# DLRM tower: weight loading moved to the SP queue, new staging places for the third pair-weight chunk and W_top2, and a reordered start on ScalarE and VectorE

A Trainium2 kernel in raw Bass, reviewed for correctness before it was run.

## The reference

~~~python
import numpy as np
import jax
import jax.numpy as jnp
def _softmax(x, axis=-1):
    return jax.nn.softmax(x, axis=axis)
def _gelu(x):
    return jax.nn.gelu(x, approximate=True)
def _silu(x):
    return jax.nn.silu(x)
def _sigmoid(x):
    return jax.nn.sigmoid(x)
def _layernorm(x, axis=-1, eps=1e-05):
    m = jnp.mean(x, axis=axis, keepdims=True)
    v = jnp.var(x, axis=axis, keepdims=True)
    return (x - m) / jnp.sqrt(v + eps)
def _scatter_add(tgt, idx, src, axis=0):
    return tgt.at[idx].add(src)
def _segment_sum(src, seg, n):
    return jax.ops.segment_sum(src, seg, n)
kernel_name = 'mk_dlrm_tower_d1_rec_r8_a15af1'
def setup_inputs(seed: int=0):
    np.random.seed(seed)
    _w = jnp.asarray
    def _rec_inputs():
        import jax
        import jax.numpy as jnp
        _tk = jax.random.key(seed)
        ids = jnp.stack([jax.random.randint(jax.random.fold_in(_tk, 200 + f), (2048,), 0, v, jnp.int32) for f, v in enumerate([1250, 1000, 1250, 1000, 12500, 12500, 12500, 12500, 125000, 12500, 1250, 1000, 12500, 1250, 1000, 12500, 12500, 12500, 1000, 1000, 1000, 1000, 1000, 1000, 1000, 1000])], axis=1)
        tbl_0 = 0.05 * jax.random.normal(jax.random.fold_in(_tk, 500 + 0), (1250, 128), jnp.float32)
        tbl_1 = 0.05 * jax.random.normal(jax.random.fold_in(_tk, 500 + 1), (1000, 128), jnp.float32)
        tbl_2 = 0.05 * jax.random.normal(jax.random.fold_in(_tk, 500 + 2), (1250, 128), jnp.float32)
        tbl_3 = 0.05 * jax.random.normal(jax.random.fold_in(_tk, 500 + 3), (1000, 128), jnp.float32)
        tbl_4 = 0.05 * jax.random.normal(jax.random.fold_in(_tk, 500 + 4), (12500, 128), jnp.float32)
        tbl_5 = 0.05 * jax.random.normal(jax.random.fold_in(_tk, 500 + 5), (12500, 128), jnp.float32)
        tbl_6 = 0.05 * jax.random.normal(jax.random.fold_in(_tk, 500 + 6), (12500, 128), jnp.float32)
        tbl_7 = 0.05 * jax.random.normal(jax.random.fold_in(_tk, 500 + 7), (12500, 128), jnp.float32)
        tbl_8 = 0.05 * jax.random.normal(jax.random.fold_in(_tk, 500 + 8), (125000, 128), jnp.float32)
        tbl_9 = 0.05 * jax.random.normal(jax.random.fold_in(_tk, 500 + 9), (12500, 128), jnp.float32)
        tbl_10 = 0.05 * jax.random.normal(jax.random.fold_in(_tk, 500 + 10), (1250, 128), jnp.float32)
        tbl_11 = 0.05 * jax.random.normal(jax.random.fold_in(_tk, 500 + 11), (1000, 128), jnp.float32)
        tbl_12 = 0.05 * jax.random.normal(jax.random.fold_in(_tk, 500 + 12), (12500, 128), jnp.float32)
        tbl_13 = 0.05 * jax.random.normal(jax.random.fold_in(_tk, 500 + 13), (1250, 128), jnp.float32)
        tbl_14 = 0.05 * jax.random.normal(jax.random.fold_in(_tk, 500 + 14), (1000, 128), jnp.float32)
        tbl_15 = 0.05 * jax.random.normal(jax.random.fold_in(_tk, 500 + 15), (12500, 128), jnp.float32)
        tbl_16 = 0.05 * jax.random.normal(jax.random.fold_in(_tk, 500 + 16), (12500, 128), jnp.float32)
        tbl_17 = 0.05 * jax.random.normal(jax.random.fold_in(_tk, 500 + 17), (12500, 128), jnp.float32)
        tbl_18 = 0.05 * jax.random.normal(jax.random.fold_in(_tk, 500 + 18), (1000, 128), jnp.float32)
        tbl_19 = 0.05 * jax.random.normal(jax.random.fold_in(_tk, 500 + 19), (1000, 128), jnp.float32)
        tbl_20 = 0.05 * jax.random.normal(jax.random.fold_in(_tk, 500 + 20), (1000, 128), jnp.float32)
        tbl_21 = 0.05 * jax.random.normal(jax.random.fold_in(_tk, 500 + 21), (1000, 128), jnp.float32)
        tbl_22 = 0.05 * jax.random.normal(jax.random.fold_in(_tk, 500 + 22), (1000, 128), jnp.float32)
        tbl_23 = 0.05 * jax.random.normal(jax.random.fold_in(_tk, 500 + 23), (1000, 128), jnp.float32)
        tbl_24 = 0.05 * jax.random.normal(jax.random.fold_in(_tk, 500 + 24), (1000, 128), jnp.float32)
        tbl_25 = 0.05 * jax.random.normal(jax.random.fold_in(_tk, 500 + 25), (1000, 128), jnp.float32)
        _rk = jax.random.fold_in(_tk, 7)
        r_dense_features = -0.000520686 + 1.00062 * jax.random.normal(jax.random.fold_in(_rk, 101), (2048, 128), jnp.float32)
        W_top1 = 0.0405887 * jax.random.normal(jax.random.fold_in(_tk, 801), (607, 512), jnp.float32)
        W_top2 = 0.0441942 * jax.random.normal(jax.random.fold_in(_tk, 802), (512, 256), jnp.float32)
        W_top3 = 0.0625 * jax.random.normal(jax.random.fold_in(_tk, 803), (256, 1), jnp.float32)
        b_top1 = jnp.zeros((512,), jnp.float32)
        b_top2 = jnp.zeros((256,), jnp.float32)
        return (r_dense_features, ids, tbl_0, tbl_1, tbl_2, tbl_3, tbl_4, tbl_5, tbl_6, tbl_7, tbl_8, tbl_9, tbl_10, tbl_11, tbl_12, tbl_13, tbl_14, tbl_15, tbl_16, tbl_17, tbl_18, tbl_19, tbl_20, tbl_21, tbl_22, tbl_23, tbl_24, tbl_25, W_top1, b_top1, W_top2, b_top2, W_top3)
    r_dense_features, ids, tbl_0, tbl_1, tbl_2, tbl_3, tbl_4, tbl_5, tbl_6, tbl_7, tbl_8, tbl_9, tbl_10, tbl_11, tbl_12, tbl_13, tbl_14, tbl_15, tbl_16, tbl_17, tbl_18, tbl_19, tbl_20, tbl_21, tbl_22, tbl_23, tbl_24, tbl_25, W_top1, b_top1, W_top2, b_top2, W_top3 = _rec_inputs()
    def _L0_rec_setup():
        import jax, jax.numpy as jnp
        import numpy as np
        B, F, D = (2048, 26, 128)
        key = jax.random.key(seed)
        k1, k2 = jax.random.split(key)
        dense_features = jax.random.normal(k1, (B, D), dtype=jnp.float32)
        sparse_values = jax.random.normal(k2, (B, F, D), dtype=jnp.float32)
        return {'dense_features': dense_features, 'sparse_values': sparse_values}
    _L0_rec_all = _L0_rec_setup()
    _L0_rec_in = {k: v for k, v in _L0_rec_all.items() if k in ()}
    del _L0_rec_all
    return {'r_dense_features': r_dense_features, 'ids': ids, 'tbl_0': tbl_0, 'tbl_1': tbl_1, 'tbl_2': tbl_2, 'tbl_3': tbl_3, 'tbl_4': tbl_4, 'tbl_5': tbl_5, 'tbl_6': tbl_6, 'tbl_7': tbl_7, 'tbl_8': tbl_8, 'tbl_9': tbl_9, 'tbl_10': tbl_10, 'tbl_11': tbl_11, 'tbl_12': tbl_12, 'tbl_13': tbl_13, 'tbl_14': tbl_14, 'tbl_15': tbl_15, 'tbl_16': tbl_16, 'tbl_17': tbl_17, 'tbl_18': tbl_18, 'tbl_19': tbl_19, 'tbl_20': tbl_20, 'tbl_21': tbl_21, 'tbl_22': tbl_22, 'tbl_23': tbl_23, 'tbl_24': tbl_24, 'tbl_25': tbl_25, 'W_top1': W_top1, 'b_top1': b_top1, 'W_top2': W_top2, 'b_top2': b_top2, 'W_top3': W_top3}
def reference(r_dense_features, ids, tbl_0, tbl_1, tbl_2, tbl_3, tbl_4, tbl_5, tbl_6, tbl_7, tbl_8, tbl_9, tbl_10, tbl_11, tbl_12, tbl_13, tbl_14, tbl_15, tbl_16, tbl_17, tbl_18, tbl_19, tbl_20, tbl_21, tbl_22, tbl_23, tbl_24, tbl_25, W_top1, b_top1, W_top2, b_top2, W_top3):
    import jax
    import jax.numpy as jnp
    def _L0_rec_ref(dense_features, sparse_values):
        import jax, jax.numpy as jnp
        import numpy as np
        B, F, D = (2048, 26, 128)
        sd = jnp.einsum('bfd,bd->bf', sparse_values, dense_features)
        ss = jnp.einsum('bfd,bgd->bfg', sparse_values, sparse_values)
        iu, ju = jnp.triu_indices(F, k=1)
        pairs = ss[:, iu, ju]
        return jnp.concatenate([dense_features, sd, pairs], axis=1)
    e = jnp.stack([tbl_0[ids[:, 0]], tbl_1[ids[:, 1]], tbl_2[ids[:, 2]], tbl_3[ids[:, 3]], tbl_4[ids[:, 4]], tbl_5[ids[:, 5]], tbl_6[ids[:, 6]], tbl_7[ids[:, 7]], tbl_8[ids[:, 8]], tbl_9[ids[:, 9]], tbl_10[ids[:, 10]], tbl_11[ids[:, 11]], tbl_12[ids[:, 12]], tbl_13[ids[:, 13]], tbl_14[ids[:, 14]], tbl_15[ids[:, 15]], tbl_16[ids[:, 16]], tbl_17[ids[:, 17]], tbl_18[ids[:, 18]], tbl_19[ids[:, 19]], tbl_20[ids[:, 20]], tbl_21[ids[:, 21]], tbl_22[ids[:, 22]], tbl_23[ids[:, 23]], tbl_24[ids[:, 24]], tbl_25[ids[:, 25]]], axis=1)
    z = _L0_rec_ref(r_dense_features, e)
    z = z.reshape(z.shape[0], -1)
    h = jnp.concatenate([z, r_dense_features], axis=1)
    h = jnp.maximum(h @ W_top1 + b_top1, 0.0)
    h = jnp.maximum(h @ W_top2 + b_top2, 0.0)
    y = h @ W_top3
    return y
_drawn_inputs = setup_inputs
def setup_inputs(seed=0):
    import zlib
    import numpy as np
    out = dict(_drawn_inputs(seed))
    spreads = {'b_top1': (0.0, 0.1), 'b_top2': (0.0, 0.1)}
    factors = {}
    for name, (base, spread) in spreads.items():
        noise = np.random.default_rng([zlib.crc32(name.encode()), seed]).standard_normal(out[name].shape)
        drawn = base * np.exp(spread * noise) if base else spread * noise
        out[name] = jnp.asarray(drawn.astype(out[name].dtype))
    for name, factor in factors.items():
        out[name] = (out[name] * factor).astype(out[name].dtype)
    return out
~~~

## The kernel before

This version passed the check below.

~~~python
from contextlib import ExitStack
import concourse.bass as bass
from concourse import mybir
ALU = mybir.AluOpType
ACT = mybir.ActivationFunctionType
F32 = mybir.dt.float32
F32R = mybir.dt.float32r
I32 = mybir.dt.int32
P = 128
U = 2
BS = U * P
NOH = 8
S = 4
K = P // S
PAD = 32
OH_BUFS = 3
RAWS = 3
TB = 3
BANK = 512
def last_use(n, per_block, buffers):
    if n >= buffers:
        return per_block + n - buffers + 1
    before = [m for m in range(per_block) if m % buffers == n % buffers]
    return before[-1] + 1
def build_dlrm_tower(nc, dense, ids, ids_t, tables, w1, b1, w2, b2, w3, out):
    B, D = dense.shape
    F = len(tables)
    TG = F - NOH
    NB = B // BS
    VOH = tables[TG].shape[0]
    NCH = 8
    CR = VOH // NCH
    NG = TG + 1
    GROUPS = [(g, min(g + 4, NG)) for g in range(0, NG, 4)]
    OGROUPS = [(g, min(g + 2, NOH)) for g in range(0, NOH, 2)]
    NGR, NOG = len(GROUPS), len(OGROUPS)
    TILE_GROUPS = U * NGR
    TURNS = TILE_GROUPS + NOG
    TURN_ORDER = [(0, 0), (0, 1), ("oh", 0)] + [(0, g) for g in range(2, NGR)]
    TURN_ORDER += [("oh", g) for g in range(1, NOG)] + [(1, g) for g in range(NGR)]
    turn_use = {what: n for n, what in enumerate(TURN_ORDER)}
    TURNED_0 = NGR + NOG
    NPAIR = (F + 1) * F // 2
    pair_at = [c * F - c * (c - 1) // 2 for c in range(F + 1)]
    CS = next(c for c in range(F) if NPAIR - pair_at[c] <= P)
    FA, FB = pair_at[CS], NPAIR - pair_at[CS]
    CHUNKS = [(0, FB), (FA, NPAIR), (FB, FA)]
    H1, H2 = w1.shape[1], w2.shape[1]
    N1, N2 = H1 // P, H2 // P
    SETS = BANK // PAD
    GB = K // SETS
    JGROUPS = [(j, min(j + 4, F - CS)) for j in range(0, F - CS, 4)]
    POSTS = len(JGROUPS) + 2
    assert D == P and NB * BS == B and CR * NCH == VOH and CR <= P and CS <= F - CS and FA - FB <= FB
    assert N1 * BS == NCH * D == 2 * H1 == N1 * H2
    assert all(t.shape[0] == VOH for t in tables[TG:])
    with ExitStack() as ctx:
        def sb(name, shape, dt=F32):
            return ctx.enter_context(nc.sbuf_tensor(name, shape, dt))
        def psum(name):
            return ctx.enter_context(nc.psum_tensor(name, [P, BANK], F32))
        def sem(name):
            return ctx.enter_context(nc.semaphore(name))
        ones = sb("ones", [P, P])
        ident = sb("ident", [P, P])
        row_of = sb("row_of", [P, NCH], I32)
        idx = [sb(f"idx{u}", [P, F], I32) for u in range(U)]
        rows = [sb(f"rows{u}", [P, NG, D]) for u in range(U)]
        ids_bc = sb("ids_bc", [P, NOH, BS], I32)
        onehot = [sb(f"onehot{i}", [P, NCH, BS], F32R) for i in range(OH_BUFS)]
        raw = [sb(f"raw{i}", [P, N1 * BS]) for i in range(2)]
        h1 = raw[0][:].rearrange("p (n j) -> p n j", j=BS)
        gram_flat = sb("gram", [P, (F - CS) * P])
        gram = gram_flat[:].rearrange("p (j c i) -> p j c i", c=2, i=U * K)
        tbl_raw = [x[:, 0:NCH * D].rearrange("p (c d) -> p c d", d=D) for x in (raw[0], raw[1], gram_flat)]
        w_dense, w_dense2 = raw[0][:, 0:H1], raw[0][:, H1:2 * H1]
        w_pair_01 = raw[1][0:FB, :].rearrange("p (q n) -> p q n", n=H1)
        w_pair_2 = raw[0][0:FA - FB, 0:H1]
        w2_raw = raw[1][:, 0:N1 * H2].rearrange("p (k n) -> p k n", n=H2)
        tbl_hi = [sb(f"tbl_hi{i}", [P, NCH, D], F32R) for i in range(NOH)]
        tbl_lo = [sb(f"tbl_lo{i}", [P, NCH, D], F32R) for i in range(NOH)]
        slot_flat = sb("slot_flat", [P, U, P * (F + 1) + PAD - F - 1])
        slot_t = slot_flat[:, :, 0:P * (F + 1)].rearrange("d u (j f) -> d u j f", f=F + 1)
        pairs = sb("pairs", [P, S, FA])
        pairs_hi = sb("pairs_hi", [FB, 3, BS], F32R)
        pairs_lo = sb("pairs_lo", [FB, 3, BS], F32R)
        dense_hi = sb("dense_hi", [P, BS], F32R)
        dense_lo = sb("dense_lo", [P, BS], F32R)
        h1_hi = sb("h1_hi", [P, N1, BS], F32R)
        h1_lo = sb("h1_lo", [P, N1, BS], F32R)
        h2 = sb("h2", [P, N2, BS])
        y_row = sb("y_row", [1, BS])
        w_dense_hi = sb("w_dense_hi", [P, H1], F32R)
        w_dense_lo = sb("w_dense_lo", [P, H1], F32R)
        w_pair_hi = sb("w_pair_hi", [FB, 3, H1], F32R)
        w_pair_lo = sb("w_pair_lo", [FB, 3, H1], F32R)
        w2_hi = sb("w2_hi", [P, N1, H2], F32R)
        w2_lo = sb("w2_lo", [P, N1, H2], F32R)
        w3_sb = sb("w3_sb", [P, N2])
        b1_sb = sb("b1_sb", [P, N1])
        b2_sb = sb("b2_sb", [P, N2])
        turn_bank = [psum(f"turn_bank{i}") for i in range(TB)]
        gram_bank = psum("gram_bank")
        post_bank = [psum(f"post_bank{i}") for i in range(2)]
        mlp_bank = [psum(f"mlp_bank{i}") for i in range(2)]
        idx_landed = [sem(f"idx_landed{u}") for u in range(U)]
        dense_landed = [sem(f"dense_landed{u}") for u in range(U)]
        rows_landed = [[sem(f"rows_landed{u}_{g}") for g in range(NGR)] for u in range(U)]
        ids_bc_landed = sem("ids_bc_landed")
        tbl_landed = [sem(f"tbl_landed{i}") for i in range(RAWS)]
        w1_landed = sem("w1_landed")
        w2_landed = sem("w2_landed")
        vectors_landed = sem("vectors_landed")
        out_stored = sem("out_stored")
        ones_made = sem("ones_made")
        consts_made = sem("consts_made")
        pads_made = sem("pads_made")
        w_dense_made = sem("w_dense_made")
        w_hi_made = sem("w_hi_made")
        w_lo_made = sem("w_lo_made")
        hi_made = sem("hi_made")
        lo_made = sem("lo_made")
        onehot_made = sem("onehot_made")
        turned = sem("turned")
        picked = sem("picked")
        turn_copied = sem("turn_copied")
        dense_hi_made = sem("dense_hi_made")
        dense_lo_made = sem("dense_lo_made")
        gram_made = sem("gram_made")
        gram_copied = sem("gram_copied")
        post_made = sem("post_made")
        post_copied = sem("post_copied")
        pairs_hi_made = sem("pairs_hi_made")
        l1_made = sem("l1_made")
        h1_made = sem("h1_made")
        h1_lo_made = sem("h1_lo_made")
        l2_made = sem("l2_made")
        h2_made = sem("h2_made")
        l3_made = sem("l3_made")
        y_made = sem("y_made")
        sp_passed = sem("sp_passed")
        pool_passed = sem("pool_passed")
        pe_passed = sem("pe_passed")
        block = ctx.enter_context(nc.Block())
        def load_table(engine, i):
            src = tables[TG + i].rearrange("(c p) d -> p c d", p=CR)
            engine.dma_start(tbl_raw[i % RAWS][0:CR], src).then_inc(tbl_landed[i % RAWS], 16)
        @block.sync
        def _(sp):
            def load_idx(b, u):
                sp.dma_start(idx[u][:], ids[bass.ds(b * BS + u * P, P), :]).then_inc(idx_landed[u], 16)
            def load_dense(b, u):
                sp.dma_start(rows[u][:, 0, :],
                             dense[bass.ds(b * BS + u * P, P), :]).then_inc(dense_landed[u], 16)
            def load_ids_bc(b):
                src = ids_t[TG:F, bass.ds(b * BS, BS)].partition_broadcast(P)
                sp.dma_start(ids_bc[:], src).then_inc(ids_bc_landed, 16)
            load_idx(0, 0)
            load_ids_bc(0)
            load_dense(0, 0)
            load_idx(0, 1)
            for i in range(2, NOH):
                if i >= RAWS:
                    sp.wait_ge(lo_made, i - RAWS + 1)
                load_table(sp, i)
            load_dense(0, 1)
            sp.dma_start(w3_sb[:], w3).then_inc(vectors_landed, 16)
            sp.dma_start(b1_sb[:], b1).then_inc(vectors_landed, 16)
            sp.dma_start(b2_sb[:], b2).then_inc(vectors_landed, 16)
            with sp.Fori(1, NB) as b:
                for u in range(U):
                    for g in range(NGR):
                        lo, hi = GROUPS[g]
                        sp.wait_ge(rows_landed[u][g], b * 16 * (hi - max(lo, 1)))
                        sp.sem_inc(sp_passed, 1)
                    load_idx(b, u)
                    sp.wait_ge(turned, (b - 1) * TILE_GROUPS + u * NGR + 1)
                    load_dense(b, u)
                    if u == 0:
                        sp.wait_ge(onehot_made, b * NOH)
                        load_ids_bc(b)
        @block.gpsimd
        def _(pool):
            nc.gpsimd.memset(ones[:], 1.0).then_inc(ones_made, 1)
            pool.wait_ge(ones_made, 1)
            nc.gpsimd.affine_select(out=ident[:], in_=ones[:], compare_op=ALU.is_equal, fill=0.0, base=0,
                                    pattern=[[-1, P]], channel_multiplier=1).then_inc(consts_made, 1)
            nc.gpsimd.iota(row_of[:], pattern=[[CR, NCH]], base=0, channel_multiplier=1).then_inc(consts_made, 1)
            def gather(b, first):
                for u in range(U):
                    pool.wait_ge(idx_landed[u], (b + 1) * 16)
                    for g, (lo, hi) in enumerate(GROUPS):
                        if not first:
                            pool.wait_ge(turned, (b - 1) * TILE_GROUPS + u * NGR + g + 1)
                            pool.sem_inc(pool_passed, 1)
                        for slot in range(max(lo, 1), hi):
                            t = slot - 1
                            nc.gpsimd.indirect_dma_start(
                                rows[u][:, slot, :], None, tables[t],
                                bass.IndirectOffsetOnAxis(ap=idx[u][:, t:t + 1], axis=0),
                            ).then_inc(rows_landed[u][g], 16)
            gather(0, True)
            with pool.Fori(1, NB) as b:
                gather(b, False)
        @block.tensor
        def _(pe):
            def turn_tile(b, u, first, groups=range(NGR)):
                for g in groups:
                    lo, hi = GROUPS[g]
                    n = turn_use[u, g]
                    if lo == 0:
                        pe.wait_ge(dense_landed[u], (b + 1) * 16)
                    pe.wait_ge(rows_landed[u][g], (b + 1) * 16 * (hi - max(lo, 1)))
                    if not first or n >= TB:
                        pe.wait_ge(turn_copied, (b - 1) * TURNS + last_use(n, TURNS, TB))
                    for slot in range(lo, hi):
                        j = slot - lo
                        mm = nc.tensor.transpose(turn_bank[n % TB][:, j * P:(j + 1) * P],
                                                 rows[u][:, slot, :], ident[:])
                    mm.then_inc(turned, 1)
            def pick(b, first, groups=range(NOG)):
                for g in groups:
                    lo, hi = OGROUPS[g]
                    n = turn_use["oh", g]
                    if not first or n >= TB:
                        pe.wait_ge(turn_copied, (b - 1) * TURNS + last_use(n, TURNS, TB))
                    for i in range(lo, hi):
                        pe.wait_ge(onehot_made, b * NOH + i + 1)
                        if first:
                            pe.wait_ge(lo_made, i + 1)
                        for c in range(NCH):
                            for part in (tbl_hi, tbl_lo):
                                mm = nc.tensor.matmul(
                                    turn_bank[n % TB][:, (i - lo) * BS:(i - lo + 1) * BS],
                                    part[i][0:CR, c, :], onehot[i % OH_BUFS][0:CR, c, :],
                                    start=(c == 0 and part is tbl_hi), stop=(c == NCH - 1 and part is tbl_lo))
                        mm.then_inc(picked, 1)
            def gram_tile(b, u, first, banks=range(GB)):
                pe.wait_ge(turn_copied, b * TURNS + (TURNS if u else TURNED_0))
                for h in banks:
                    if not first or u or h:
                        pe.wait_ge(gram_copied, (b * U + u) * GB + h)
                    for k in range(SETS):
                        for s in range(S):
                            at = s * K + h * SETS + k
                            mm = nc.tensor.matmul(gram_bank[s * PAD:(s + 1) * PAD, k * PAD:k * PAD + F],
                                                  slot_flat[:, u, at * (F + 1):at * (F + 1) + PAD],
                                                  slot_t[:, u, at, 0:F],
                                                  start=True, stop=True, tile_position=(0, s * PAD))
                    mm.then_inc(gram_made, 1)
            def turn_gram(b, first, groups=range(len(JGROUPS))):
                for n in groups:
                    lo, hi = JGROUPS[n]
                    if n == 0:
                        pe.wait_ge(gram_copied, (b + 1) * U * GB)
                    if not first or n >= 2:
                        pe.wait_ge(post_copied, (b - 1) * POSTS + last_use(n, POSTS, 2))
                        pe.sem_inc(pe_passed, 1)
                    for j in range(lo, hi):
                        mm = nc.tensor.transpose(post_bank[n % 2][:, (j - lo) * P:(j - lo + 1) * P],
                                                 gram_flat[:, j * P:(j + 1) * P], ident[:])
                    mm.then_inc(post_made, 1)
            def turn_pairs(b):
                n = len(JGROUPS)
                pe.wait_ge(post_copied, b * POSTS + n)
                pe.sem_inc(pe_passed, 1)
                for s in range(S):
                    mm = nc.tensor.transpose(post_bank[n % 2][0:FB, s * P:(s + 1) * P],
                                             pairs[:, s, 0:FB], ident[:])
                mm.then_inc(post_made, 1)
                for s in range(S):
                    at = s * U * K
                    mm = nc.tensor.transpose(post_bank[(n + 1) % 2][0:FA - FB, at:at + U * K],
                                             pairs[0:U * K, s, FB:FA], ident[0:U * K, 0:U * K])
                mm.then_inc(post_made, 1)
            def split_product(dst, w_hi, w_lo, x_hi, x_lo, start, stop):
                nc.tensor.matmul(dst, w_hi, x_hi, start=start, stop=False)
                nc.tensor.matmul(dst, w_hi, x_lo, start=False, stop=False)
                return nc.tensor.matmul(dst, w_lo, x_hi, start=False, stop=stop)
            def layer1(b, first):
                if first:
                    pe.wait_ge(w_lo_made, 4)
                    pe.wait_ge(vectors_landed, 3 * 16)
                pe.wait_ge(dense_lo_made, b + 1)
                pe.wait_ge(post_copied, (b + 1) * POSTS)
                for n in range(N1):
                    if not first and n == 0:
                        pe.wait_ge(h2_made, b * N2)
                    if not first and n == 2:
                        pe.wait_ge(y_made, b)
                    dst = mlp_bank[n // 2][:, (n % 2) * BS:(n % 2 + 1) * BS]
                    at = slice(n * P, (n + 1) * P)
                    split_product(dst, w_dense_hi[:, at], w_dense_lo[:, at], dense_hi[:], dense_lo[:], True, False)
                    for q, (lo, hi) in enumerate(CHUNKS):
                        mm = split_product(dst, w_pair_hi[0:hi - lo, q, at], w_pair_lo[0:hi - lo, q, at],
                                           pairs_hi[0:hi - lo, q, :], pairs_lo[0:hi - lo, q, :], False, q == 2)
                    if n % 2:
                        mm.then_inc(l1_made, 1)
            def layer2(b, parts=range(N2)):
                for m in parts:
                    for k in range(N1):
                        if m == 0:
                            pe.wait_ge(h1_lo_made, b * N1 + max(k, 1) + 1)
                        at = slice(m * P, (m + 1) * P)
                        mm = split_product(mlp_bank[0][:, m * BS:(m + 1) * BS], w2_hi[:, k, at], w2_lo[:, k, at],
                                           h1_hi[:, k, :], h1_lo[:, k, :], k == 0, k == N1 - 1)
                if m == N2 - 1:
                    mm.then_inc(l2_made, 1)
            def layer3(b):
                for k in range(N2):
                    pe.wait_ge(h2_made, b * N2 + k + 1)
                    mm = nc.tensor.matmul(mlp_bank[1][0:1, 0:BS], w3_sb[:, k:k + 1], h2[:, k, :],
                                          start=(k == 0), stop=(k == N2 - 1))
                mm.then_inc(l3_made, 1)
            pe.wait_ge(consts_made, 1)
            turn_tile(0, 0, True, range(0, 2))
            pick(0, True, range(0, 1))
            turn_tile(0, 0, True, range(2, NGR))
            pick(0, True, range(1, NOG))
            pe.wait_ge(pads_made, 1)
            gram_tile(0, 0, True)
            turn_tile(0, 1, True)
            gram_tile(0, 1, True, range(0, 1))
            def body(b, second):
                turn_tile(b, 0, False, range(0, 2))
                pick(b, False, range(0, 1))
                gram_tile(b - 1, 1, second, range(1, GB))
                turn_tile(b, 0, False, range(2, NGR))
                turn_gram(b - 1, second, range(0, 2))
                pick(b, False, range(1, 2))
                turn_gram(b - 1, second, range(2, len(JGROUPS)))
                pick(b, False, range(2, NOG))
                turn_pairs(b - 1)
                gram_tile(b, 0, False, range(0, 1))
                layer1(b - 1, second)
                gram_tile(b, 0, False, range(1, GB))
                turn_tile(b, 1, False, range(0, 2))
                layer2(b - 1, range(0, 1))
                turn_tile(b, 1, False, range(2, 3))
                layer2(b - 1, range(1, N2))
                turn_tile(b, 1, False, range(3, NGR))
                layer3(b - 1)
                gram_tile(b, 1, False, range(0, 1))
            body(1, True)
            with pe.Fori(2, NB) as b:
                body(b, False)
            gram_tile(NB - 1, 1, False, range(1, GB))
            turn_gram(NB - 1, False)
            turn_pairs(NB - 1)
            layer1(NB - 1, False)
            layer2(NB - 1)
            layer3(NB - 1)
        @block.scalar
        def _(act):
            def copy_tile(b, u, first, groups=range(NGR)):
                if not first and 0 in groups:
                    act.wait_ge(gram_made, ((b - 1) * U + u + 1) * GB)
                    act.wait_ge(dense_lo_made, b)
                for g in groups:
                    lo, hi = GROUPS[g]
                    n = turn_use[u, g]
                    act.wait_ge(turned, b * TILE_GROUPS + u * NGR + g + 1)
                    src = turn_bank[n % TB][:, 0:(hi - lo) * P].rearrange("d (f j) -> d j f", j=P)
                    nc.scalar.copy(slot_t[:, u, :, lo:hi], src).then_inc(turn_copied, 1)
            def copy_picked(b, first, groups):
                if not first and 0 in groups:
                    act.wait_ge(gram_made, b * U * GB)
                for g in groups:
                    lo, hi = OGROUPS[g]
                    n = turn_use["oh", g]
                    act.wait_ge(picked, b * NOH + hi)
                    dst = slot_t[:, :, :, NG + lo:NG + hi]
                    src = turn_bank[n % TB][:, 0:(hi - lo) * BS].rearrange("d (f u j) -> d u j f", u=U, j=P)
                    nc.scalar.copy(dst, src).then_inc(turn_copied, 1)
            def copy_dense(b, first):
                act.wait_ge(turn_copied, b * TURNS + turn_use[1, 0] + 1)
                if not first:
                    act.wait_ge(l1_made, b * (N1 // 2))
                src = slot_t[:, :, :, 0].rearrange("d u (s k) -> d s u k", s=S)
                dst = dense_hi[:].rearrange("d (s u k) -> d s u k", s=S, u=U)
                nc.scalar.copy(dst, src).then_inc(dense_hi_made, 1)
            def relu1(b):
                for n in range(N1):
                    if n % 2 == 0:
                        act.wait_ge(l1_made, b * (N1 // 2) + n // 2 + 1)
                    src = mlp_bank[n // 2][:, (n % 2) * BS:(n % 2 + 1) * BS]
                    nc.scalar.activation(h1[:, n, :], src, ACT.Relu, bias=b1_sb[:, n:n + 1])
                    nc.scalar.activation(h1_hi[:, n, :], src, ACT.Relu, bias=b1_sb[:, n:n + 1]).then_inc(h1_made, 1)
            def relu2(b):
                act.wait_ge(l2_made, b + 1)
                for m in range(N2):
                    nc.scalar.activation(h2[:, m, :], mlp_bank[0][:, m * BS:(m + 1) * BS],
                                         ACT.Relu, bias=b2_sb[:, m:m + 1]).then_inc(h2_made, 1)
            def store_y(b, first):
                act.wait_ge(l3_made, b + 1)
                if not first:
                    act.wait_ge(out_stored, b * 16)
                src = mlp_bank[1][0:1, 0:BS].rearrange("o (s u k) -> o s u k", s=S, u=U)
                dst = y_row[:].rearrange("o (u s k) -> o s u k", s=S, u=U)
                nc.scalar.copy(dst, src).then_inc(y_made, 1)
                act.wait_ge(y_made, b + 1)
                act.dma_start(out[bass.ds(b * BS, BS), :].rearrange("j o -> o j"), y_row[:]).then_inc(out_stored, 16)
            load_table(act, 0)
            load_table(act, 1)
            def split_table(i):
                act.wait_ge(tbl_landed[i % RAWS], (i // RAWS + 1) * 16)
                nc.scalar.copy(tbl_hi[i][0:CR], tbl_raw[i % RAWS][0:CR]).then_inc(hi_made, 1)
            split_table(0)
            split_table(1)
            split_table(2)
            copy_tile(0, 0, True, range(0, 2))
            split_table(3)
            copy_picked(0, True, range(0, 1))
            split_table(4)
            for g in range(2, NGR):
                copy_tile(0, 0, True, range(g, g + 1))
                if g + 3 < NOH:
                    split_table(g + 3)
            for i in range(NGR + 3, NOH):
                split_table(i)
            copy_picked(0, True, range(1, NOG - 1))
            act.wait_ge(lo_made, NOH)
            act.dma_start(w_dense, w1[0:D, :]).then_inc(w1_landed, 16)
            act.dma_start(w_dense2, w1[D + NPAIR:2 * D + NPAIR, :]).then_inc(w1_landed, 16)
            for q, (lo, hi) in enumerate(CHUNKS[0:2]):
                act.dma_start(w_pair_01[:, q, :], w1[D + lo:D + hi, :]).then_inc(w1_landed, 16)
            copy_picked(0, True, range(NOG - 1, NOG))
            copy_tile(0, 1, True, range(0, 2))
            act.wait_ge(w_dense_made, 1)
            nc.scalar.copy(w_dense_hi[:], w_dense).then_inc(w_hi_made, 1)
            nc.scalar.copy(w_pair_hi[:, 0:2, :], w_pair_01).then_inc(w_hi_made, 1)
            act.wait_ge(w_lo_made, 1)
            act.dma_start(w_pair_2, w1[D + CHUNKS[2][0]:D + CHUNKS[2][1], :]).then_inc(w1_landed, 16)
            act.wait_ge(w_lo_made, 2)
            act.dma_start(w2_raw, w2.rearrange("(k p) n -> p k n", p=P)).then_inc(w2_landed, 16)
            copy_tile(0, 1, True, range(2, NGR))
            copy_dense(0, True)
            act.wait_ge(w1_landed, 5 * 16)
            nc.scalar.copy(w_pair_hi[0:FA - FB, 2, :], w_pair_2).then_inc(w_hi_made, 1)
            act.wait_ge(w2_landed, 16)
            nc.scalar.copy(w2_hi[:], w2_raw).then_inc(w_hi_made, 1)
            def body(b, second):
                copy_tile(b, 0, False, range(0, 2))
                copy_picked(b, False, range(0, 1))
                copy_tile(b, 0, False, range(2, NGR))
                copy_picked(b, False, range(1, NOG))
                relu1(b - 1)
                copy_tile(b, 1, False, range(0, 3))
                relu2(b - 1)
                copy_tile(b, 1, False, range(3, NGR))
                store_y(b - 1, second)
                copy_dense(b, False)
            act.wait_ge(w_lo_made, 3)
            body(1, True)
            with act.Fori(2, NB) as b:
                body(b, False)
            relu1(NB - 1)
            relu2(NB - 1)
            store_y(NB - 1, False)
            act.wait_ge(out_stored, NB * 16)
        @block.vector
        def _(dve):
            def make_onehot(b, i, first):
                if i == 0:
                    dve.wait_ge(ids_bc_landed, (b + 1) * 16)
                if not first or i >= OH_BUFS:
                    dve.wait_ge(picked, (b - 1) * NOH + last_use(i, NOH, OH_BUFS))
                nc.vector.tensor_tensor(
                    onehot[i % OH_BUFS][0:CR], ids_bc[0:CR, i:i + 1, :].to_broadcast([CR, NCH, BS]),
                    row_of[0:CR, :].unsqueeze(2).to_broadcast([CR, NCH, BS]), ALU.is_equal,
                ).then_inc(onehot_made, 1)
            def copy_gram(b, u, h):
                dve.wait_ge(gram_made, (b * U + u) * GB + h + 1)
                src = gram_bank[:].rearrange("p (k c) -> p c k", c=PAD)
                at = slice(u * K + h * SETS, u * K + (h + 1) * SETS)
                nc.vector.tensor_copy(gram[:, 0:CS, 0, at], src[:, 0:CS, :])
                nc.vector.tensor_copy(gram[:, :, 1, at], src[:, CS:F, :]).then_inc(gram_copied, 1)
            def pack_pairs(b, groups=range(len(JGROUPS))):
                for n in groups:
                    lo, hi = JGROUPS[n]
                    dve.wait_ge(post_made, b * POSTS + n + 1)
                    for j in range(lo, hi):
                        for part, c in enumerate((j, CS + j)):
                            if part == 0 and c >= CS:
                                continue
                            at = slice(part * U * K, (part + 1) * U * K)
                            src = post_bank[n % 2][at, (j - lo) * P:(j - lo + 1) * P]
                            src = src.rearrange("p (s a) -> p s a", a=PAD)[:, :, c + 1:F + 1]
                            dst = pairs[at, :, pair_at[c] - part * FA:pair_at[c + 1] - part * FA]
                            cp = nc.vector.tensor_copy(dst, src)
                    cp.then_inc(post_copied, 1)
            def split_pairs(b):
                for i in range(2):
                    n = len(JGROUPS) + i
                    dve.wait_ge(post_made, b * POSTS + n + 1)
                    if i == 0:
                        src = post_bank[n % 2][0:FB, :].rearrange("p (s c j) -> p c s j", s=S, c=2)
                        hi, lo = (x[:, 0:2, :].rearrange("p c (s j) -> p c s j", s=S)
                                  for x in (pairs_hi, pairs_lo))
                    else:
                        src = post_bank[n % 2][0:FA - FB, 0:BS]
                        hi, lo = (x[0:FA - FB, 2, :] for x in (pairs_hi, pairs_lo))
                    nc.vector.tensor_copy(hi, src).then_inc(pairs_hi_made, 1)
                    dve.wait_ge(pairs_hi_made, b * 2 + i + 1)
                    nc.vector.tensor_tensor(lo, src, hi.bitcast(F32), ALU.subtract).then_inc(post_copied, 1)
            def split_dense(b):
                dve.wait_ge(dense_hi_made, b + 1)
                nc.vector.tensor_tensor(
                    dense_lo[:].rearrange("d (s u k) -> d s u k", s=S, u=U),
                    slot_t[:, :, :, 0].rearrange("d u (s k) -> d s u k", s=S),
                    dense_hi[:].bitcast(F32).rearrange("d (s u k) -> d s u k", s=S, u=U),
                    ALU.subtract).then_inc(dense_lo_made, 1)
            def split_h1(b):
                for n in range(N1):
                    dve.wait_ge(h1_made, b * N1 + n + 1)
                    nc.vector.tensor_tensor(h1_lo[:, n, :], h1[:, n, :], h1_hi[:, n, :].bitcast(F32),
                                            ALU.subtract).then_inc(h1_lo_made, 1)
            nc.vector.memset(slot_flat[:, :, P * (F + 1):], 0.0).then_inc(pads_made, 1)
            nc.vector.memset(gram[:, CS:, 0, :], 0.0)
            dve.wait_ge(consts_made, 2)
            for i in range(NOH):
                dve.wait_ge(hi_made, i + 1)
                nc.vector.tensor_tensor(tbl_lo[i][0:CR], tbl_raw[i % RAWS][0:CR],
                                        tbl_hi[i][0:CR].bitcast(F32), ALU.subtract).then_inc(lo_made, 1)
                make_onehot(0, i, True)
            def split_weight(i, lo, hi, whole):
                dve.wait_ge(w_hi_made, i + 1)
                nc.vector.tensor_tensor(lo, whole, hi.bitcast(F32), ALU.subtract).then_inc(w_lo_made, 1)
            copy_gram(0, 0, 0)
            dve.wait_ge(w1_landed, 4 * 16)
            nc.vector.tensor_tensor(w_dense, w_dense, w_dense2, ALU.add).then_inc(w_dense_made, 1)
            copy_gram(0, 0, 1)
            split_weight(0, w_dense_lo[:], w_dense_hi[:], w_dense)
            split_weight(1, w_pair_lo[:, 0:2, :], w_pair_hi[:, 0:2, :], w_pair_01)
            for i in range(OH_BUFS):
                make_onehot(1, i, False)
            split_dense(0)
            copy_gram(0, 1, 0)
            split_weight(2, w_pair_lo[0:FA - FB, 2, :], w_pair_hi[0:FA - FB, 2, :], w_pair_2)
            split_weight(3, w2_lo[:], w2_hi[:], w2_raw)
            def steps(b, last):
                make_onehot(b, OH_BUFS, False)
                make_onehot(b, OH_BUFS + 1, False)
                copy_gram(b - 1, 1, 1)
                pack_pairs(b - 1, range(0, 2))
                for i in range(OH_BUFS + 2, NOH):
                    make_onehot(b, i, False)
                pack_pairs(b - 1, range(2, len(JGROUPS)))
                split_pairs(b - 1)
                copy_gram(b, 0, 0)
                split_h1(b - 1)
                copy_gram(b, 0, 1)
                if not last:
                    for i in range(OH_BUFS):
                        make_onehot(b + 1, i, False)
                split_dense(b)
                copy_gram(b, 1, 0)
            with dve.Fori(1, NB - 1) as b:
                steps(b, False)
            steps(NB - 1, True)
            copy_gram(NB - 1, 1, 1)
            pack_pairs(NB - 1)
            split_pairs(NB - 1)
            split_h1(NB - 1)
def kernel(**inputs):
    import numpy as _np
    import concourse.bacc as _bacc
    from concourse import mybir as _mybir
    from concourse.bass_utils import run_bass_kernel_spmd as _run
    nc = _bacc.Bacc("TRN2", target_bir_lowering=False, num_devices=1)
    arrays = {}
    def given(name, array):
        a = _np.ascontiguousarray(array)
        arrays[f"in_{name}_dram"] = a
        return nc.dram_tensor(f"in_{name}_dram", a.shape, _mybir.dt.from_np(a.dtype), kind="ExternalInput").ap()
    dense = given("r_dense_features", inputs["r_dense_features"])
    ids = given("ids", inputs["ids"])
    ids_t = given("ids_t", _np.asarray(inputs["ids"]).T)
    tables = [given(f"tbl_{t}", inputs[f"tbl_{t}"]) for t in range(inputs["ids"].shape[1])]
    w1, w2 = given("W_top1", inputs["W_top1"]), given("W_top2", inputs["W_top2"])
    b1, b2, w3 = (given(n, _np.asarray(inputs[n]).reshape(-1, 128).T) for n in ("b_top1", "b_top2", "W_top3"))
    out = nc.dram_tensor("out_0_dram", (dense.shape[0], 1), _mybir.dt.float32, kind="ExternalOutput").ap()
    build_dlrm_tower(nc, dense, ids, ids_t, tables, w1, b1, w2, b2, w3, out)
    r = _run(nc, [arrays], core_ids=[0])
    return r.results[0]["out_0_dram"]
~~~

## The change

The change takes the weight loads out of ScalarE's prologue and issues them from the SP queue, so that ScalarE can go straight through block 0's copies out of PSUM. The third chunk of pair weights is staged in `h2`, which is idle until the first `relu2`, so it can load early. W_top2 is staged in `raw[0]` once the dense weights have been split. On VectorE, the prologue's three block 0 Gram copies, the first one-hots of block 1 and the dense split come before the weight splits, and SP's first block is peeled so that the W_top2 load fits between its two halves.

~~~diff
--- before.py
+++ after.py
@@ -51,9 +51,9 @@
     GB = K // SETS
     JGROUPS = [(j, min(j + 4, F - CS)) for j in range(0, F - CS, 4)]
     POSTS = len(JGROUPS) + 2
     assert D == P and NB * BS == B and CR * NCH == VOH and CR <= P and CS <= F - CS and FA - FB <= FB
-    assert N1 * BS == NCH * D == 2 * H1 == N1 * H2
+    assert N1 * BS == NCH * D == 2 * H1 == N1 * H2 and N2 * BS == H1
     assert all(t.shape[0] == VOH for t in tables[TG:])
     with ExitStack() as ctx:
         def sb(name, shape, dt=F32):
             return ctx.enter_context(nc.sbuf_tensor(name, shape, dt))
@@ -74,10 +74,11 @@
         gram = gram_flat[:].rearrange("p (j c i) -> p j c i", c=2, i=U * K)
         tbl_raw = [x[:, 0:NCH * D].rearrange("p (c d) -> p c d", d=D) for x in (raw[0], raw[1], gram_flat)]
         w_dense, w_dense2 = raw[0][:, 0:H1], raw[0][:, H1:2 * H1]
         w_pair_01 = raw[1][0:FB, :].rearrange("p (q n) -> p q n", n=H1)
-        w_pair_2 = raw[0][0:FA - FB, 0:H1]
-        w2_raw = raw[1][:, 0:N1 * H2].rearrange("p (k n) -> p k n", n=H2)
+        w2_raw = raw[0][:, 0:N1 * H2].rearrange("p (k n) -> p k n", n=H2)
+        h2 = sb("h2", [P, N2, BS])
+        w_pair_2 = h2[0:FA - FB, :, :].rearrange("p n j -> p (n j)")
         tbl_hi = [sb(f"tbl_hi{i}", [P, NCH, D], F32R) for i in range(NOH)]
         tbl_lo = [sb(f"tbl_lo{i}", [P, NCH, D], F32R) for i in range(NOH)]
         slot_flat = sb("slot_flat", [P, U, P * (F + 1) + PAD - F - 1])
         slot_t = slot_flat[:, :, 0:P * (F + 1)].rearrange("d u (j f) -> d u j f", f=F + 1)
@@ -87,9 +88,8 @@
         dense_hi = sb("dense_hi", [P, BS], F32R)
         dense_lo = sb("dense_lo", [P, BS], F32R)
         h1_hi = sb("h1_hi", [P, N1, BS], F32R)
         h1_lo = sb("h1_lo", [P, N1, BS], F32R)
-        h2 = sb("h2", [P, N2, BS])
         y_row = sb("y_row", [1, BS])
         w_dense_hi = sb("w_dense_hi", [P, H1], F32R)
         w_dense_lo = sb("w_dense_lo", [P, H1], F32R)
         w_pair_hi = sb("w_pair_hi", [FB, 3, H1], F32R)
@@ -163,23 +163,35 @@
                 if i >= RAWS:
                     sp.wait_ge(lo_made, i - RAWS + 1)
                 load_table(sp, i)
             load_dense(0, 1)
+            sp.dma_start(w_pair_2, w1[D + CHUNKS[2][0]:D + CHUNKS[2][1], :]).then_inc(w1_landed, 16)
+            sp.wait_ge(lo_made, NOH)
+            sp.dma_start(w_dense, w1[0:D, :]).then_inc(w1_landed, 16)
+            sp.dma_start(w_dense2, w1[D + NPAIR:2 * D + NPAIR, :]).then_inc(w1_landed, 16)
+            for q, (lo, hi) in enumerate(CHUNKS[0:2]):
+                sp.dma_start(w_pair_01[:, q, :], w1[D + lo:D + hi, :]).then_inc(w1_landed, 16)
             sp.dma_start(w3_sb[:], w3).then_inc(vectors_landed, 16)
             sp.dma_start(b1_sb[:], b1).then_inc(vectors_landed, 16)
             sp.dma_start(b2_sb[:], b2).then_inc(vectors_landed, 16)
-            with sp.Fori(1, NB) as b:
+            def load_block(b, u):
+                for g in range(NGR):
+                    lo, hi = GROUPS[g]
+                    sp.wait_ge(rows_landed[u][g], b * 16 * (hi - max(lo, 1)))
+                    sp.sem_inc(sp_passed, 1)
+                load_idx(b, u)
+                sp.wait_ge(turned, (b - 1) * TILE_GROUPS + u * NGR + 1)
+                load_dense(b, u)
+                if u == 0:
+                    sp.wait_ge(onehot_made, b * NOH)
+                    load_ids_bc(b)
+            load_block(1, 0)
+            sp.wait_ge(w_lo_made, 1)
+            sp.dma_start(w2_raw, w2.rearrange("(k p) n -> p k n", p=P)).then_inc(w2_landed, 16)
+            load_block(1, 1)
+            with sp.Fori(2, NB) as b:
                 for u in range(U):
-                    for g in range(NGR):
-                        lo, hi = GROUPS[g]
-                        sp.wait_ge(rows_landed[u][g], b * 16 * (hi - max(lo, 1)))
-                        sp.sem_inc(sp_passed, 1)
-                    load_idx(b, u)
-                    sp.wait_ge(turned, (b - 1) * TILE_GROUPS + u * NGR + 1)
-                    load_dense(b, u)
-                    if u == 0:
-                        sp.wait_ge(onehot_made, b * NOH)
-                        load_ids_bc(b)
+                    load_block(b, u)
         @block.gpsimd
         def _(pool):
             nc.gpsimd.memset(ones[:], 1.0).then_inc(ones_made, 1)
             pool.wait_ge(ones_made, 1)
@@ -417,26 +429,14 @@
                 if g + 3 < NOH:
                     split_table(g + 3)
             for i in range(NGR + 3, NOH):
                 split_table(i)
-            copy_picked(0, True, range(1, NOG - 1))
-            act.wait_ge(lo_made, NOH)
-            act.dma_start(w_dense, w1[0:D, :]).then_inc(w1_landed, 16)
-            act.dma_start(w_dense2, w1[D + NPAIR:2 * D + NPAIR, :]).then_inc(w1_landed, 16)
-            for q, (lo, hi) in enumerate(CHUNKS[0:2]):
-                act.dma_start(w_pair_01[:, q, :], w1[D + lo:D + hi, :]).then_inc(w1_landed, 16)
-            copy_picked(0, True, range(NOG - 1, NOG))
-            copy_tile(0, 1, True, range(0, 2))
+            copy_picked(0, True, range(1, NOG))
+            copy_tile(0, 1, True)
+            copy_dense(0, True)
             act.wait_ge(w_dense_made, 1)
             nc.scalar.copy(w_dense_hi[:], w_dense).then_inc(w_hi_made, 1)
             nc.scalar.copy(w_pair_hi[:, 0:2, :], w_pair_01).then_inc(w_hi_made, 1)
-            act.wait_ge(w_lo_made, 1)
-            act.dma_start(w_pair_2, w1[D + CHUNKS[2][0]:D + CHUNKS[2][1], :]).then_inc(w1_landed, 16)
-            act.wait_ge(w_lo_made, 2)
-            act.dma_start(w2_raw, w2.rearrange("(k p) n -> p k n", p=P)).then_inc(w2_landed, 16)
-            copy_tile(0, 1, True, range(2, NGR))
-            copy_dense(0, True)
-            act.wait_ge(w1_landed, 5 * 16)
             nc.scalar.copy(w_pair_hi[0:FA - FB, 2, :], w_pair_2).then_inc(w_hi_made, 1)
             act.wait_ge(w2_landed, 16)
             nc.scalar.copy(w2_hi[:], w2_raw).then_inc(w_hi_made, 1)
             def body(b, second):
@@ -526,17 +526,18 @@
             def split_weight(i, lo, hi, whole):
                 dve.wait_ge(w_hi_made, i + 1)
                 nc.vector.tensor_tensor(lo, whole, hi.bitcast(F32), ALU.subtract).then_inc(w_lo_made, 1)
             copy_gram(0, 0, 0)
-            dve.wait_ge(w1_landed, 4 * 16)
+            make_onehot(1, 0, False)
+            copy_gram(0, 0, 1)
+            for i in range(1, OH_BUFS):
+                make_onehot(1, i, False)
+            split_dense(0)
+            dve.wait_ge(w1_landed, 5 * 16)
             nc.vector.tensor_tensor(w_dense, w_dense, w_dense2, ALU.add).then_inc(w_dense_made, 1)
-            copy_gram(0, 0, 1)
+            copy_gram(0, 1, 0)
             split_weight(0, w_dense_lo[:], w_dense_hi[:], w_dense)
             split_weight(1, w_pair_lo[:, 0:2, :], w_pair_hi[:, 0:2, :], w_pair_01)
-            for i in range(OH_BUFS):
-                make_onehot(1, i, False)
-            split_dense(0)
-            copy_gram(0, 1, 0)
             split_weight(2, w_pair_lo[0:FA - FB, 2, :], w_pair_hi[0:FA - FB, 2, :], w_pair_2)
             split_weight(3, w2_lo[:], w2_hi[:], w2_raw)
             def steps(b, last):
                 make_onehot(b, OH_BUFS, False)
~~~

## The check

The check is the build for the chip, then a run in the instruction-level simulator with its race detector on. The run must end, and the outputs must be finite and agree with the reference within bounds. The ways it can end:

A. it passes
B. a data race: two accesses to the same memory (SBUF, PSUM or DRAM) that nothing orders, a PSUM bank conflict among them
C. a semaphore race: a wait that different increments can meet, or an increment or clear that is not ordered with a wait and can change what the wait sees
D. deadlock or hang: instructions wait on each other for ever, whether the build finds the cycle, the simulator stops, or the run times out
E. NaN or inf turns up in an output or on the way
F. wrong values: finite, but they differ from the reference by more than the check allows
G. a read of memory that was never written or still holds another tile's data, or an access out of bounds
H. the build refuses the kernel: no space, an operand or instruction that the hardware rules do not allow, or a check of the builder such as low-precision accumulation
I. the chip stops the program with an error

## The review, before the run

Constants: NB=8, NGR=5, NOG=4, TURNS=14, CS=11, FA=231, FB=120, N1=4, N2=2, H1=512, POSTS=6, GB=2.

**`raw[0]`, the riskiest buffer.** It holds tables 0, 3 and 6, then `w_dense`/`w_dense2`, then `w2_raw`, then `h1`.
- Tables to dense weights: SP waits `sp.wait_ge(lo_made, NOH)`. Each `lo_made` step follows its `hi_made`, so both engines have finished reading. The same wait frees `raw[1]` for `w_pair_01`.
- Dense weights to `w2_raw`: SP waits `sp.wait_ge(w_lo_made, 1)`. That step is `split_weight(0)`, which waits for `w_hi_made` 1. ScalarE's copy behind it waits for `w_dense_made`. The add, the hi copy and the lo subtract are therefore all complete.
- `w2_raw` to `h1`: this place deserves the least trust. ScalarE still waits only `act.wait_ge(w_lo_made, 3)`, while the last reader of `w2_raw` is `split_weight(3)`, step 4. `relu1(0)` first waits for `l1_made` 1. `layer1(0, True)` raises that only after `pe.wait_ge(w_lo_made, 4)`, so the order holds through TensorE.

**`h2` as `w_pair_2`.** The shape is [111, 512], because N2·BS = 512 = H1, and only rows 0:111 are read. The DMA is the first access to it. ScalarE's read follows `w_dense_made`, which follows VectorE's `w1_landed` wait at 80. VectorE's read ends at `w_lo_made` 3. `relu2(0)` comes after ScalarE's own wait for 3 and after `l2_made`. Layer 3 sees only `relu2` data.

**`w1_landed`.** Five DMAs of 16 give 80, and the only wait is `5 * 16`, so a partial count from DMAs in flight cannot satisfy it. ScalarE's reads of `w_pair_01` and `w_pair_2` inherit this order through `w_dense_made`. `w2_landed` has one DMA and one wait at 16. ScalarE raises `w_hi_made` four times in the order 0, 1, 2, 3, which `split_weight` follows.

**Deadlock, SP.** SP now stops at `lo_made` 8. Table 7's load needs only 5, and `load_dense(0, 1)` is issued before the stop. Lo step 7 follows one-hot 6, which needs `picked` 4, which needs block 0 rows, ScalarE copies, and VectorE's `onehot_made` 4 and `lo_made` 4. Nothing there needs a later SP instruction. `load_block(1, 0)` then needs block 0 gathers, `turned` 1 and `onehot_made` 8.

**Deadlock, VectorE.** `make_onehot(1, 0, False)` now sits between the two Gram copies. It needs `ids_bc_landed` 32, from `load_block(1, 0)`, which comes before SP's `w_lo_made` wait. It also needs `picked` 7, reached before `gram_tile(0, 0)`. One-hots 1 and 2 need `picked` 8 and 6.

`split_dense(0)` needs `copy_dense(0)`, so all of `copy_tile(0, 1, True)`. TensorE reaches those transposes after `gram_copied` 1, already given. `copy_gram(0, 1, 0)` needs `gram_made` 3, which needs `gram_copied` 2, given earlier in VectorE's order. Then `split_weight(0)` frees SP for W_top2, ScalarE makes `w_hi_made` 4, and `split_weight(3)` completes.

`load_block(1, 1)` waits behind `w_lo_made` 1, but only block 1's second half needs it, and no prologue step does.

**Peeled SP loop.** Blocks 1 and then 2 to 7 give the same trips and values: `turned` 1 and 6 for block 1, and `onehot_made` 8 for block 1 then 16 for block 2.

**PSUM.** `gram_copied` still counts 1, 2, 3 in the prologue and 4 in `steps(1)`, so TensorE rewrites `gram_bank` only after each copy. The turn banks keep their copy order.

**`gram_flat`.** Tables 2 and 5 are consumed before the Gram copies. TensorE waits for `lo_made` in `pick`, ahead of the `gram_made` that gates the copy.

**Build and numerics.** The same tensors are allocated, only in another order. The new loads are plain fp32 DMAs on a hardware queue. The W_top1 row ranges are unchanged, so the arithmetic is the same.

A: 92%, B: 3%, C: 1%, D: 2%, E: 0.3%, F: 0.7%, G: 0.4%, H: 0.5%, I: 0.1%.

Forecast: A

## The result

The version passed the check.

## Which parts matter

Each of these was run through the same check:

- the change without its part at lines 91 to 167 (from `h2 = sb("h2", [P, N2, BS])`) of the kernel before: was refused by the build ("ValueError: Tensor name 'h2' already used (TensorDebugInfo(tensor_name='h2', format='NHC', shape=VecI64([128, 2, 256]))) /   line 579, in kernel: build_dlrm_tower(nc, dense, ids, ids_t, tables, w1, b1, w2, b2, w3, out) /   line 92, in build_dlrm_tower: h2 = sb("h2", [P, N2, BS])")
- the change without its part at lines 170 to 181 (from `with sp.Fori(1, NB) as b:`) of the kernel before: deadlocked ("DeadlockException: Deadlock detected! / simulate(): machine quiescent with 15 timeline(s) still parked — deadlock: /   core 0 I-2354: parked on SemWait { wait: SyncWait { sync_type: semaphore, id: 119, ant_name: Some("w2_landed"), wait_mode: sem_ge_imm, wait_value: Some(16), wait_reg: None }, receive_overhead_ns: 8 }")
- the change without its part at lines 432 to 538 (from `act.wait_ge(w_lo_made, 1)`) of the kernel before: failed with a semaphore race ("SemaphoreRace: DVE (I-2629) waits for semaphore $118 w1_landed >= 64, which can be met by SP (I-68) (incremented it to 16), SP (I-70) (incremented it to 32), SP (I-71) (incremented it to 48), SP (I-72) (incremented it to 64) and also by SP (I-70) (incremented it to 32), SP (I-71) (incremented it to 48), SP (I-72) (incremented it to 64), SP (I-73) (incremented it to 80): on hardware the wait may pass after either.")

## Why

The riskiest places hold for reasons that can be read off the lines. Two of them are also tested by runs with a part left out.

**`w1_landed`.** Five SP loads raise it by 16 each, to 80. The only wait is VectorE's `dve.wait_ge(w1_landed, 5 * 16)`, so no subset can meet it. ScalarE's reads of `w_pair_01` and `w_pair_2` come after `act.wait_ge(w_dense_made, 1)`, and that increment sits behind VectorE's wait.

Without the part at lines 432 to 538 the old wait at 64 stays, and the check reports "SemaphoreRace: DVE (I-2629) waits for semaphore $118 w1_landed >= 64". The message names two sets of four SP increments that reach 64. The slip is to move `w_pair_2` into the group and keep `4 * 16`: the wait could then pass with one of SP's five loads missing; the two sets in the message lack the last and the first. That variant also kept ScalarE's old loads of `w_pair_2` and W_top2 and VectorE's old order, so it does not judge the new order alone.

**W_top2.** ScalarE's `act.wait_ge(w2_landed, 16)` is the only wait on that semaphore, and the load in the peeled SP block is now the only increment. Without the part at lines 170 to 181 the load is gone, and the run ends with a wait on `w2_landed` for 16 still parked.

**The place of that load on SP.** `load_block(1, 0)` comes first, then `sp.wait_ge(w_lo_made, 1)`. On VectorE, `make_onehot(1, 0, False)` comes first, then `split_weight(0)`. The one-hot needs `ids_bc_landed` 32, which `load_block(1, 0)` supplies, so SP can go on to its wait. With the W_top2 load ahead of `load_block(1, 0)`, SP would wait for VectorE's split and VectorE for SP's ids. Not run.

**`raw[0]`.** Tables 0, 3 and 6 are finished by `sp.wait_ge(lo_made, NOH)`. The dense halves are finished by `w_lo_made` 1, since that subtract waits for ScalarE's copy, and the copy waits for the add.

`h1` is protected less directly. ScalarE waits only `act.wait_ge(w_lo_made, 3)`, while `split_weight(3)`, the last reader of `w2_raw`, raises step 4. But `relu1(0)` waits for `l1_made`, and TensorE raises that only after `pe.wait_ge(w_lo_made, 4)`. The same `layer1(0, True)` also waits for `post_copied` 6, which VectorE raises in `steps(1, False)`, behind `split_weight(3)` in its own order, so a second wait stands behind that one. Neither was run left out.

**`h2` as staging.** `split_weight(2)` is the last reader of `w_pair_2` and raises step 3, so ScalarE's wait for 3 now guards exactly this buffer before `relu2(0)`.

**VectorE's new order.** `copy_gram(0, 0, 0)` stands before `split_dense(0)`. TensorE needs its `gram_copied` 1 to finish `gram_tile(0, 0, True)` and reach the transposes that `copy_dense(0, True)` depends on. With `split_dense(0)` ahead of that copy, the engines would wait in a ring. Not run.

**What stays open.** The build error "Tensor name 'h2' already used" shows only that the declaration had to move, not that the staging is ordered. No variant tests the `raw[0]` chain or the `h2` chain. They rest on the lines and on the full run passing with the race detector on. Nothing shown measures whether the new order is faster.

## On a chip

The pass does not show how the five loads on `w1_landed` overlap on hardware. The Trainium skill's page "DMA: Bandwidth & Descriptors" says a partial count does not tell which bytes have landed, and the code waits only for the full 80. Float32r accuracy and real timing on a chip are not settled by anything shown.

## The review in hindsight

The forecast was right. Two steps decided it. For `raw[0]`, the review did not stop at ScalarE's wait for 3: it saw that `w2_raw`'s last reader raises step 4 and followed `l1_made` back to TensorE's `pe.wait_ge(w_lo_made, 4)`.

For `w1_landed`, it counted five increments against one wait at 80 and said a partial count "cannot satisfy it". The run that kept the wait at 64 failed on exactly that point.

It also placed `load_block(1, 0)` before SP's `w_lo_made` wait and checked that `make_onehot(1, 0, False)` depends on it, which closes the most likely new deadlock. "`w2_landed` has one DMA and one wait at 16" agrees with the run in which the load was missing and the wait stayed parked. No real flaw stands out.

## What to carry to other kernels

When loads move to another queue and share a semaphore, count every increment that can be in flight at each wait. A wait below the full total can be met by different subsets, as the run with the wait at 64 showed.
When the only load behind a wait moves, check that the new place still issues it: the run without it deadlocked on `w2_landed`.
When a staging buffer changes places, find its last reader again and trace which wait now covers it, through a third engine if need be.
